# A change to a kernel

A Trainium2 kernel in raw Bass. Each change is traced through the code before it is run; then its result is given, and at the end why.

## The inputs

From the reference program:

~~~python
kernel_name = 'mk_seq_postln_d1_jaxref_r8_65a276'
~~~

The reference program's inputs, by name, type and shape:

~~~text
L0_attn_hidden: float32 [8, 256, 128]
L0_attn_W_in: float32 [128, 1028]
L0_attn_dt_bias: float32 [4]
L0_attn_A_log: float32 [4]
L0_attn_norm_weight: float32 [256]
L0_attn_W_out: float32 [256, 128]
L0_ffn_shared_w1: float32 [128, 512]
L0_ffn_shared_b1: float32 [512]
L0_ffn_shared_w2: float32 [512, 128]
L0_ffn_shared_b2: float32 [128]
L0_ffn_router_w: float32 [128, 8]
L0_ffn_router_b: float32 [8]
L0_ffn_exp_w1: float32 [8, 128, 512]
L0_ffn_exp_b1: float32 [8, 512]
L0_ffn_exp_w2: float32 [8, 512, 128]
L0_ffn_exp_b2: float32 [8, 128]
~~~

## The kernel

This version passes the check below. Parts that the changes do not touch are left out, as marked.

~~~python
from contextlib import ExitStack
import numpy as np
import concourse.bass as bass
from concourse import mybir
ALU = mybir.AluOpType
ACT = mybir.ActivationFunctionType
F32 = mybir.dt.float32
AX_X = mybir.AxisListType.X
P = 128
NSEQ, L = 8, 256
T = NSEQ * L
NT = T // P
H, HD = 4, 64
HALF = 32
DI = H * HD
FF, NE = 512, 8
FC = FF // P
CH = 512
NCH = T // CH
Z0, X0, B0, C0, DT0 = 0, DI, 2 * DI, 3 * DI, 4 * DI
RMS_EPS, LN_EPS = 1e-6, 1e-5
MAGIC = 12582912.0
TURN = 6.283185005187988
FAR = 1e30
def build(nc, hidden, w_in, w_dt, dt_bias, a_log, norm_w, w_out, inv_freq, w1, w2,
          router_w, router_b, comb_dram, out):
    ctx = ExitStack()
    with ctx:
        def sb(name, shape, dt=F32):
            return ctx.enter_context(nc.sbuf_tensor(name, shape, dt))
        def sem(name):
            return ctx.enter_context(nc.semaphore(name))
        hid = sb("hid", [P, NT, P])
# ... lines 34 to 43 left out
        ident = sb("ident", [P, P])
# ... lines 45 to 61 left out
        U = sb("U", [P, 4, L])
        V = sb("V", [P, 4, L])
        R = sb("R", [P, 4, L])
        Bm = sb("Bm", [P, H, 2, L])
        D = sb("D", [P, H, 3, P])
        E = sb("E", [P, H, 3, P])
# ... lines 68 to 71 left out
        ssq = sb("ssq", [P, 2])
        rms = sb("rms", [P, 2])
        yT = sb("yT", [P, 2, 2, P])
        x1p = sb("x1p", [P, 2, P])
        st = sb("st", [P, 2, 6])
        mv = sb("mv", [P, 2, 2])
        rstd = sb("rstd", [P, 2])
        x1 = sb("x1", [P, 2, P])
        x1Tb = sb("x1Tb", [P, L])
        x1T = sb("x1T", [P, T])
        logits = sb("logits", [P, NT, NE])
        rt = sb("rt", [P, 8, NT, NE])
        rs = sb("rs", [P, 8, NT])
        iota8 = sb("iota8", [P, NT, NE])
        combT = sb("combT", [P, P])
        w1r = sb("w1r", [P, 2, FF + FC + 1])
        w2r = sb("w2r", [P, 2, FC, P])
        tmp = sb("tmp", [P, 2, CH])
        fst = sb("fst", [P, 4, 6])
        fmv = sb("fmv", [P, 4, 2])
        frs = sb("frs", [P, 4])
        outb = sb("outb", [P, NT, P])
        cbc = [cosT, sinT]
        g = [sc1, sc2]
        acc = dt
        ps = ctx.enter_context(nc.psum_tensor("ps", [P, 8, 512], F32))
        Zb = ps[:, 0, :]
        BCb = ps[:, 1:3, :].rearrange("p a b -> p (a b)").rearrange("p (f t) -> p f t", t=L)
        S0b = ps[:, 3:5, :].rearrange("p a b -> p (a b)").rearrange("p (h t) -> p h t", t=L)
        S1b = ps[:, 5, :].rearrange("p (h t) -> p h t", t=P)
        Yb = ps[:, 6, :].rearrange("p (j f) -> p j f", j=2)
        Mb = ps[:, 7, :]
        dtb = ps[:, 4:8, :].rearrange("p a b -> p (a b)")
        s_hid = [sem(f"s_hid{q}") for q in range(4)]
# ... lines 106 to 150 left out
        s_yTc = sem("s_yTc")
        s_o = sem("s_o")
        s_x1p = sem("s_x1p")
        s_st = sem("s_st")
        s_mv = sem("s_mv")
        s_rstd = sem("s_rstd")
        s_x1 = sem("s_x1")
        s_x1T = sem("s_x1T")
        s_x1Tb = sem("s_x1Tb")
        s_x1Tc = sem("s_x1Tc")
        s_lg = sem("s_lg")
        s_lgc = sem("s_lgc")
        s_rt = sem("s_rt")
        s_rte = sem("s_rte")
        s_cT = sem("s_cT")
        s_cTc = sem("s_cTc")
        s_cd = sem("s_cd")
        s_cbc = [sem(f"s_cbc{q}") for q in range(2)]
        s_we = [sem(f"s_we{q}") for q in range(2)]
        s_h = sem("s_h")
        s_g = sem("s_g")
        s_O = sem("s_O")
        s_ob = sem("s_ob")
        s_acc = sem("s_acc")
        s_ft = sem("s_ft")
        s_fst = sem("s_fst")
        s_fmv = sem("s_fmv")
        s_frs = sem("s_frs")
        s_fin = sem("s_fin")
        s_out = sem("s_out")
        block = ctx.enter_context(nc.Block())
        NVEC = 8
        @block.sync
        def _(sp):
            hv = hidden.rearrange("(n p) d -> p n d", p=P)
            for q in range(4):
                sp.dma_start(hid[:, 4 * q:4 * q + 4, :], hv[:, 4 * q:4 * q + 4, :]).then_inc(s_hid[q], 16)
            def load_expert(e, slot):
                sp.dma_start(w1r[:, slot, :], w1[e]).then_inc(s_we[slot], 16)
                sp.dma_start(w2r[:, slot, :, :], w2[e].rearrange("(c p) d -> p c d", p=P)).then_inc(s_we[slot], 16)
            def load_combine(e, slot):
                src = comb_dram.rearrange("(n e) t -> e n t", e=NE)[e]
                sp.dma_start(cbc[slot][:, :].rearrange("p (n t) -> p n t", t=P),
                             src[None, :, :].broadcast_to([P, NT, P])).then_inc(s_cbc[slot], 16)
            load_expert(0, 0)
            load_expert(1, 1)
            sp.wait_ge(s_cTc, 1)
            sp.dma_start(comb_dram, combT[:, :]).then_inc(s_cd, 16)
            sp.wait_ge(s_cd, 16)
            load_combine(0, 0)
            load_combine(1, 1)
            with sp.Fori(1, NE // 2) as k:
                for slot in range(2):
                    sp.wait_ge(s_acc, 8 * k + 4 * slot - 4)
                    load_expert(2 * k + slot, slot)
                    load_combine(2 * k + slot, slot)
            sp.wait_ge(s_acc, 4 * (NE - 1))
            load_expert(NE, 0)
            ov = out.rearrange("(n p) d -> p n d", p=P)
            for c in range(NCH):
                sp.wait_ge(s_fin, 4 * (c + 1))
                sp.dma_start(ov[:, 4 * c:4 * c + 4, :], outb[:, 4 * c:4 * c + 4, :]).then_inc(s_out, 16)
            sp.wait_ge(s_out, 16 * NCH)
        @block.gpsimd
        def _(pool):
            gp = nc.gpsimd
            gp.memset(ident[:, :], 0.0).then_inc(s_cst, 1)
            gp.memset(sel[:, :, :], 0.0).then_inc(s_cst, 1)
            pool.wait_ge(s_cst, 2)
            gp.affine_select(out=ident[:, :], in_=ident[:, :], compare_op=ALU.not_equal, fill=1.0,
                             base=0, pattern=[[-1, P]], channel_multiplier=1).then_inc(s_id, 1)
            gp.affine_select(out=sel[:, :, :], in_=sel[:, :, :], compare_op=ALU.not_equal, fill=1.0,
                             base=0, pattern=[[-HALF, H], [0, P]], channel_multiplier=1).then_inc(s_id, 1)
            gp.memset(ones[:, :], 1.0).then_inc(s_cst, 1)
            gp.memset(half[:, :], -0.5).then_inc(s_cst, 1)
            gp.memset(epsr[:, :], RMS_EPS).then_inc(s_cst, 1)
            gp.memset(epsl[:, :], LN_EPS).then_inc(s_cst, 1)
            gp.memset(Bm[:, :, :, :], 0.0).then_inc(s_cst, 1)
            gp.iota(iota8[:, :, :], pattern=[[0, NT], [1, NE]], base=0, channel_multiplier=0,
                    allow_small_or_imprecise_dtypes=True).then_inc(s_cst, 1)
# ... lines 231 to 233 left out
            def rotate(b):
                pool.wait_ge(s_uv, 2 * b + 2)
                if not isinstance(b, int) or b > 0:
                    pool.wait_ge(s_S, b)
                    pool.wait_ge(s_bm, 4 * b)
                gp.tensor_tensor(R[:, 0::2, :], U[:, 0::2, :], V[:, 1::2, :], ALU.subtract).then_inc(s_rope, 1)
                gp.tensor_tensor(R[:, 1::2, :], V[:, 0::2, :], U[:, 1::2, :], ALU.add).then_inc(s_rope, 1)
            def distances(b):
                for j in range(2):
                    if j == 1:
                        pool.wait_ge(s_D, 2 * b + 2)
                    elif not isinstance(b, int) or b > 0:
                        pool.wait_ge(s_Em, 2 * b)
                    else:
                        pool.wait_ge(s_rat, 5)
                    gp.tensor_tensor(DI0[:, j, :, :], ident[:, :].rearrange("p (o t) -> p o t", o=1).broadcast_to([P, H, P]),
                                     nratio[:, bass.ds(2 * b + j, 1), :].rearrange("p o h -> p h o").broadcast_to([P, H, P]),
                                     ALU.mult).then_inc(s_di, 1)
                for j in range(2):
                    gp.affine_select(out=D[:, :, 2 * j, :], in_=D[:, :, 2 * j, :], compare_op=ALU.is_ge,
                                     fill=FAR, base=0, pattern=[[0, H], [1, P]],
                                     channel_multiplier=-1).then_inc(s_Dm, 1)
            def diagonal(b):
                pool.wait_ge(s_E, 4 * b + 4)
                pool.wait_ge(s_di, 2 * b + 2)
                for j in range(2):
                    gp.tensor_tensor(E[:, :, 2 * j, :], E[:, :, 2 * j, :], DI0[:, j, :, :],
                                     ALU.subtract).then_inc(s_Em, 1)
            def rms_rows(b):
                pool.wait_ge(s_ssq, 2 * b + 2)
                if not isinstance(b, int) or b > 0:
                    pool.wait_ge(s_x1p, 2 * b)
                gp.tensor_tensor(rms[:, :], ssq[:, :], epsr[:, :], ALU.add).then_inc(s_rm, 1)
                pool.wait_ge(s_rm, 2 * b + 1)
                gp.tensor_tensor(rms[:, :], rms[:, :], half[:, 0:2], ALU.pow).then_inc(s_rm, 1)
            def ln_rows(b):
                pool.wait_ge(s_mv, 2 * b + 2)
                if not isinstance(b, int) or b > 0:
                    pool.wait_ge(s_x1, 2 * b)
                gp.tensor_tensor(rstd[:, :], mv[:, :, 1], epsl[:, 0:2], ALU.add).then_inc(s_rstd, 1)
                pool.wait_ge(s_rstd, 2 * b + 1)
                gp.tensor_tensor(rstd[:, :], rstd[:, :], half[:, 0:2], ALU.pow).then_inc(s_rstd, 1)
            def step(k, now=True, nxt=True, last=True):
                if last:
                    rms_rows(k - 1)
                if now:
                    distances(k)
                if last:
                    ln_rows(k - 1)
                if now:
                    diagonal(k)
                if nxt:
                    rotate(k + 1)
            steps(pool, step)
            for c in range(NCH):
                pool.wait_ge(s_fmv, 4 * c + 4)
                if c > 0:
                    pool.wait_ge(s_fin, 4 * c)
                gp.tensor_tensor(frs[:, :], fmv[:, :, 1], epsl[:, :], ALU.add).then_inc(s_frs, 1)
                pool.wait_ge(s_frs, 2 * c + 1)
                gp.tensor_tensor(frs[:, :], frs[:, :], half[:, :], ALU.pow).then_inc(s_frs, 1)
        @block.scalar
        def _(act):
# ... lines 297 to 306 left out
            act.wait_ge(s_vec, 80)
            ac.activation(vecs[:, 8:12], vecs[:, 2:6], ACT.Exp).then_inc(s_A, 1)
            act.wait_ge(s_dtp, 4)
            ac.activation(sc1[:, :], dtb, ACT.Abs, bias=vecs[:, 0:1]).then_inc(s_abs, 1)
            act.wait_ge(s_abs, 1)
            ac.activation(sc2[:, :], sc1[:, :], ACT.Exp, scale=-1.0).then_inc(s_abs, 1)
            act.wait_ge(s_abs, 2)
            for q in range(4):
                ac.activation(sc2[:, q * 512:(q + 1) * 512], sc2[:, q * 512:(q + 1) * 512], ACT.Ln,
                              bias=1.0).then_inc(s_abs, 1)
            act.wait_ge(s_tab, 3)
            ac.activation(sinT[:, :], sc2[:, :], ACT.Sin, scale=-TURN).then_inc(s_sin, 1)
            ac.activation(cosT[:, :], sc2[:, :], ACT.Abs).then_inc(s_absr, 1)
            act.wait_ge(s_absr, 1)
            act.wait_ge(s_Aneg, 2)
            ac.activation(cosT[:, :], cosT[:, :], ACT.Sin, scale=-TURN, bias=vecs[:, 12:13]).then_inc(s_cos, 1)
            def next_tile(b):
                if not isinstance(b, int) or b > 0:
                    act.wait_ge(s_zx, 2 * b)
                    act.wait_ge(s_bc, b)
                ac.copy(hTb[:, :], hidT[:, bass.ts(b, L)]).then_inc(s_hTb, 1)
            def gate(b):
                for j in range(2):
                    act.wait_ge(s_zx, 2 * b + j + 1)
                    if not isinstance(b, int) or b > 0:
                        act.wait_ge(s_sz, 2 * b + j - 1)
                    ac.activation(th[:, j, :], Zb[:, 0:DI], ACT.Tanh, scale=0.5).then_inc(s_th, 1)
            def mask(b):
                act.wait_ge(s_rope, 2 * b + 2)
                if not isinstance(b, int) or b > 0:
                    act.wait_ge(s_S, b)
                else:
                    act.wait_ge(s_cst, 7)
                for h in range(H):
                    rows = slice(HALF * h, HALF * h + HALF)
                    ac.copy(Bm[rows, h, :, :], R[rows, 0:2, :]).then_inc(s_bm, 1)
            def exponentials(b):
                act.wait_ge(s_Dm, 2 * b + 2)
                if not isinstance(b, int) or b > 0:
                    act.wait_ge(s_P, 2 * b)
                for h in range(H):
                    ac.activation(E[:, h, :, :], D[:, h, :, :], ACT.Exp, scale=vecs[:, 2 + h:3 + h]).then_inc(s_E, 1)
            def squares(b):
                act.wait_ge(s_yg, b + 1)
                if not isinstance(b, int) or b > 0:
                    act.wait_ge(s_rm, 2 * b)
                for j in range(2):
                    ac.activation(sq[:, :], yg[:, j, :], ACT.Square, scale=DI ** -0.5, accum_out=ssq[:, j:j + 1]).then_inc(s_ssq, 1)
                    act.wait_ge(s_ssq, 2 * b + j + 1)
            def copy_yT(b):
                act.wait_ge(s_yT, b + 1)
                ac.copy(yT[:, :, :, :].rearrange("p j c t -> p (j c t)"), Mb).then_inc(s_yTc, 1)
            def copy_x1T(b):
                act.wait_ge(s_x1T, b + 1)
                ac.copy(x1Tb[:, :], Mb[:, 0:L]).then_inc(s_x1Tb, 1)
                act.wait_ge(s_x1Tb, b + 1)
                ac.copy(x1T[:, bass.ts(b, L)], x1Tb[:, :]).then_inc(s_x1Tc, 1)
            def step(k, now=True, nxt=True, last=True):
                if last:
                    squares(k - 1)
                    copy_yT(k - 1)
                if nxt:
                    next_tile(k + 1)
                    gate(k + 1)
                if now:
                    exponentials(k)
                if last:
                    copy_x1T(k - 1)
                if nxt:
                    mask(k + 1)
            steps(act, step)
            act.wait_ge(s_rt, 7)
            ac.activation(rt[:, 2, :, :], rt[:, 1, :, :], ACT.Exp).then_inc(s_rte, 1)
            def gelu(u, slot, par):
                for f in range(FC):
                    act.wait_ge(s_h, 4 * u + f + 1)
                    ac.activation(g[par][:, f * CH:(f + 1) * CH], ps[:, f, :], ACT.Gelu,
                                  bias=w1r[:, slot, FF + f:FF + f + 1]).then_inc(s_g, 1)
            with act.Fori(0, NE // 2) as k:
                for j in range(8):
                    gelu(8 * k + j, j // 4, j % 2)
            for j in range(4):
                gelu(4 * NE + j, 0, j % 2)
        @block.vector
        def _(dve):
            v = nc.vector
            for q in range(4):
                dve.wait_ge(s_hT, q + 1)
                v.tensor_copy(hidT[:, 512 * q:512 * q + 512], ps[:, q, :]).then_inc(s_hTc, 1)
            dve.wait_ge(s_vec, 80)
            dve.wait_ge(s_A, 1)
            v.tensor_scalar(vecs[:, 2:6], vecs[:, 8:12], -1.0, None, ALU.mult).then_inc(s_Aneg, 1)
            v.memset(vecs[:, 12:13], float(np.pi / 2)).then_inc(s_Aneg, 1)
            for c in range(2):
                v.tensor_scalar(wout[:, c, :], wout[:, c, :], vecs[:, 6 + c:7 + c], None, ALU.mult).then_inc(s_wo, 1)
            dve.wait_ge(s_abs, 1)
            v.tensor_scalar(dt[:, :], dtb, vecs[:, 0:1], 0.0, ALU.add, ALU.max).then_inc(s_mx, 1)
            dve.wait_ge(s_mx, 1)
            for q in range(4):
                dve.wait_ge(s_abs, 3 + q)
                w = slice(q * 512, (q + 1) * 512)
                v.tensor_tensor(dt[:, w], dt[:, w], sc2[:, w], ALU.add).then_inc(s_dt, 1)
            dve.wait_ge(s_cst, 3)
            for b in range(NSEQ):
                dve.wait_ge(s_dt, b // 2 + 1)
                w = slice(b * L, (b + 1) * L)
                v.tensor_tensor_scan(cum[:, w], ones[:, :], dt[:, w], 0.0, ALU.mult, ALU.add).then_inc(s_cum, 1)
            dve.wait_ge(s_cum, NSEQ)
            v.tensor_scalar(sinT[:, :], cum[:, :], vecs[:, 1:2], float(1 / (2 * np.pi)), ALU.mult, ALU.mult).then_inc(s_tab, 1)
            dve.wait_ge(s_tab, 1)
            v.tensor_scalar(cosT[:, :], sinT[:, :], MAGIC, None, ALU.add).then_inc(s_tab, 1)
            dve.wait_ge(s_tab, 2)
            v.scalar_tensor_tensor(out=sc2[:, :], in0=cosT[:, :], scalar=MAGIC, in1=sinT[:, :],
                                   op0=ALU.subtract, op1=ALU.subtract).then_inc(s_tab, 1)
            for n, dst in enumerate((cumK, dtK, gK)):
                for q in range(4):
                    dve.wait_ge(s_tk, 4 * n + q + 1)
                    v.tensor_copy(dst[:, 4 * q:4 * q + 4, :],
                                  ps[:, q, :].rearrange("p (n h i) -> p n h i", h=H, i=HALF)[:, :, :, 0]).then_inc(s_tkc, 1)
            dve.wait_ge(s_tkc, 12)
            v.tensor_scalar(gK[:, :, :], gK[:, :, :], 1e-30, None, ALU.max).then_inc(s_rat, 1)
            dve.wait_ge(s_rat, 1)
            v.tensor_scalar(gx[:, :, :], gK[:, :, :], 0.25, None, ALU.mult).then_inc(s_rat, 1)
# ... lines 430 to 434 left out
            def bcast(ap, n):
                return ap.rearrange("p o h -> p h o").broadcast_to([P, H, n])
# ... lines 437 to 449 left out
            def turn(b):
                dve.wait_ge(s_bc, b + 1)
                if not isinstance(b, int) or b > 0:
                    dve.wait_ge(s_rope, 2 * b)
                else:
                    dve.wait_ge(s_cos, 1)
                    dve.wait_ge(s_sin, 1)
                for tab, dst in ((cosT, U), (sinT, V)):
                    v.tensor_tensor(dst[:, :, :], BCb, tab[:, bass.ts(b, L)].rearrange("p (o t) -> p o t", o=1)
                                    .broadcast_to([P, 4, L]), ALU.mult).then_inc(s_uv, 1)
            def distances(b):
                dve.wait_ge(s_cb, b + 1)
                if not isinstance(b, int) or b > 0:
                    dve.wait_ge(s_E, 4 * b)
                v.tensor_tensor(D[:, :, 0:2, :].rearrange("p h a t -> p h (a t)"), BCb, bcast(cumK[:, bass.ds(2 * b, 1), :], L),
                                ALU.subtract).then_inc(s_D, 1)
                v.tensor_tensor(D[:, :, 2, :], BCb[:, :, P:L], bcast(cumK[:, bass.ds(2 * b + 1, 1), :], P),
                                ALU.subtract).then_inc(s_D, 1)
            def weigh(b):
                dve.wait_ge(s_S, b + 1)
                dve.wait_ge(s_Em, 2 * b + 2)
                if not isinstance(b, int) or b > 0:
                    dve.wait_ge(s_pv, b)
                v.tensor_tensor(Pm[:, :, 0:2, :].rearrange("p h a t -> p h (a t)"), S0b,
                                E[:, :, 0:2, :].rearrange("p h a t -> p h (a t)"), ALU.mult).then_inc(s_P, 1)
                v.tensor_tensor(Pm[:, :, 2, :], S1b, E[:, :, 2, :], ALU.mult).then_inc(s_P, 1)
            def gated(b):
                dve.wait_ge(s_pv, b + 1)
                dve.wait_ge(s_sz, 2 * b + 2)
                if not isinstance(b, int) or b > 0:
                    dve.wait_ge(s_yT, b)
                    dve.wait_ge(s_ssq, 2 * b)
                v.tensor_tensor(yg[:, :, :], Yb, szr[:, bass.ds(2 * (b % 2), 2), :], ALU.mult).then_inc(s_yg, 1)
            def norm(b):
                dve.wait_ge(s_o, b + 1)
                dve.wait_ge(s_rm, 2 * b + 2)
                for j in range(2):
                    v.scalar_tensor_tensor(out=x1p[:, j, :], in0=Mb[:, j * P:(j + 1) * P], scalar=rms[:, j:j + 1],
                                           in1=hid[:, bass.ds(2 * b + j, 1), :].rearrange("p o d -> p (o d)"),
                                           op0=ALU.mult, op1=ALU.add).then_inc(s_x1p, 1)
                for j in range(2):
                    dve.wait_ge(s_x1p, 2 * b + j + 1)
# ... lines 492 to 496 left out
            def norm_out(b):
                dve.wait_ge(s_rstd, 2 * b + 2)
                if not isinstance(b, int) or b > 0:
                    dve.wait_ge(s_x1T, b)
                for j in range(2):
                    v.tensor_scalar(x1[:, j, :], x1p[:, j, :], mv[:, j, 0:1], rstd[:, j:j + 1],
                                    ALU.subtract, ALU.mult).then_inc(s_x1, 1)
            def keep_logits(b):
                dve.wait_ge(s_lg, b + 1)
                v.tensor_tensor(logits[:, bass.ds(2 * b, 2), :], Mb[:, L:L + 2 * NE].rearrange("p (j e) -> p j e", j=2),
                                rb[:, :].rearrange("p (o e) -> p o e", o=1).broadcast_to([P, 2, NE]),
                                ALU.add).then_inc(s_lgc, 1)
            def step(k, now=True, nxt=True, last=True):
                if now:
                    distances(k)
                if nxt:
                    gate(k + 1)
                if last:
                    norm(k - 1)
                if now:
                    weigh(k)
                if last:
                    norm_out(k - 1)
                if nxt:
                    turn(k + 1)
                if last:
                    keep_logits(k - 1)
                if now:
                    gated(k)
            dve.wait_ge(s_rw, 32)
            steps(dve, step)
            n = [0]
            def did(ins):
                n[0] += 1
                ins.then_inc(s_rt, 1)
            def rowb(i):
                return rs[:, i, :].rearrange("p (n o) -> p n o", o=1).broadcast_to([P, NT, NE])
            dve.wait_ge(s_lgc, NSEQ)
            dve.wait_ge(s_cst, 8)
            v.tensor_reduce(rs[:, 0, :], logits[:, :, :], AX_X, ALU.max).then_inc(s_rt, 1)
            dve.wait_ge(s_rt, 1)
            v.tensor_tensor(rt[:, 1, :, :], logits[:, :, :], rowb(0), ALU.subtract).then_inc(s_rt, 1)
            dve.wait_ge(s_rt, 2)
            v.tensor_scalar(rt[:, 3, :, :], iota8[:, :, :], float(NE), None, ALU.subtract).then_inc(s_rt, 1)
            v.tensor_scalar(rt[:, 4, :, :], rt[:, 1, :, :], 0.0, None, ALU.is_equal).then_inc(s_rt, 1)
            dve.wait_ge(s_rt, 4)
            v.tensor_tensor(rt[:, 5, :, :], rt[:, 4, :, :], rt[:, 3, :, :], ALU.mult).then_inc(s_rt, 1)
            dve.wait_ge(s_rt, 5)
            v.tensor_reduce(rs[:, 1, :], rt[:, 5, :, :], AX_X, ALU.min).then_inc(s_rt, 1)
            dve.wait_ge(s_rt, 6)
            v.tensor_tensor(rt[:, 4, :, :], rt[:, 3, :, :], rowb(1), ALU.is_equal).then_inc(s_rt, 1)
            dve.wait_ge(s_rt, 7)
            v.scalar_tensor_tensor(out=rt[:, 5, :, :], in0=rt[:, 4, :, :], scalar=-3e38, in1=rt[:, 1, :, :],
                                   op0=ALU.mult, op1=ALU.add).then_inc(s_rt, 1)
            dve.wait_ge(s_rt, 8)
            v.tensor_reduce(rs[:, 2, :], rt[:, 5, :, :], AX_X, ALU.max).then_inc(s_rt, 1)
            dve.wait_ge(s_rt, 9)
            v.tensor_tensor(rt[:, 6, :, :], rt[:, 5, :, :], rowb(2), ALU.is_equal).then_inc(s_rt, 1)
            dve.wait_ge(s_rt, 10)
            v.tensor_tensor(rt[:, 6, :, :], rt[:, 6, :, :], rt[:, 3, :, :], ALU.mult).then_inc(s_rt, 1)
            dve.wait_ge(s_rt, 11)
            v.tensor_reduce(rs[:, 3, :], rt[:, 6, :, :], AX_X, ALU.min).then_inc(s_rt, 1)
            dve.wait_ge(s_rt, 12)
            v.tensor_tensor(rt[:, 6, :, :], rt[:, 3, :, :], rowb(3), ALU.is_equal).then_inc(s_rt, 1)
            dve.wait_ge(s_rt, 13)
            v.tensor_tensor(rt[:, 4, :, :], rt[:, 4, :, :], rt[:, 6, :, :], ALU.add).then_inc(s_rt, 1)
            dve.wait_ge(s_rte, 1)
            v.tensor_reduce(rs[:, 4, :], rt[:, 2, :, :], AX_X, ALU.add).then_inc(s_rt, 1)
            dve.wait_ge(s_rt, 15)
            v.reciprocal(rs[:, 5, :], rs[:, 4, :]).then_inc(s_rt, 1)
            v.tensor_tensor(rt[:, 4, :, :], rt[:, 4, :, :], rt[:, 2, :, :], ALU.mult).then_inc(s_rt, 1)
            dve.wait_ge(s_rt, 17)
            v.tensor_tensor(rt[:, 4, :, :], rt[:, 4, :, :], rowb(5), ALU.mult).then_inc(s_rt, 1)
            dve.wait_ge(s_rt, 18)
            v.tensor_reduce(rs[:, 6, :], rt[:, 4, :, :], AX_X, ALU.add).then_inc(s_rt, 1)
            dve.wait_ge(s_rt, 19)
            v.tensor_scalar(rs[:, 6, :], rs[:, 6, :], 1e-9, None, ALU.add).then_inc(s_rt, 1)
            dve.wait_ge(s_rt, 20)
            v.reciprocal(rs[:, 7, :], rs[:, 6, :]).then_inc(s_rt, 1)
            dve.wait_ge(s_rt, 21)
            v.tensor_tensor(rt[:, 7, :, :], rt[:, 4, :, :], rowb(7), ALU.mult).then_inc(s_rt, 1)
            dve.wait_ge(s_cT, 1)
            v.tensor_copy(combT[:, :], ps[:, 6, 0:P]).then_inc(s_cTc, 1)
            dve.wait_ge(s_x1Tc, NSEQ)
            v.tensor_copy(acc[:, :], x1T[:, :]).then_inc(s_ob, 2)
            dve.wait_ge(s_ob, 2)
            def add_unit(u, k, slot, c, first):
                w = slice(c * CH, (c + 1) * CH)
                if c == 0:
                    dve.wait_ge(s_cbc[slot], 16 * k + 16)
                dve.wait_ge(s_O, u + 1)
                v.scalar_tensor_tensor(out=tmp[:, c % 2, :], in0=ps[:, 4 + c % 2, :], scalar=w1r[:, slot, FF + FC:FF + FC + 1],
                                       in1=cbc[slot][:, w], op0=ALU.add, op1=ALU.mult).then_inc(s_ob, 1)
                dve.wait_ge(s_ob, u + 3)
                v.tensor_tensor(acc[:, w], acc[:, w], tmp[:, c % 2, :], ALU.add).then_inc(s_acc, 1)
            with dve.Fori(0, NE // 2) as k:
                for j in range(8):
                    add_unit(8 * k + j, k, j // 4, j % 4, False)
            def finish(c):
                for q in range(4):
                    dve.wait_ge(s_ft, c + 1)
                    v.bn_stats(fst[:, q, :], ps[:, 6 + c % 2, q * P:(q + 1) * P]).then_inc(s_fst, 1)
                for q in range(4):
                    dve.wait_ge(s_fst, 4 * c + q + 1)
                    v.bn_aggr(fmv[:, q, :], fst[:, q, :]).then_inc(s_fmv, 1)
                dve.wait_ge(s_frs, 2 * c + 2)
                for q in range(4):
                    v.tensor_scalar(outb[:, 4 * c + q, :], ps[:, 6 + c % 2, q * P:(q + 1) * P], fmv[:, q, 0:1],
                                    frs[:, q:q + 1], ALU.subtract, ALU.mult).then_inc(s_fin, 1)
            for c in range(NCH):
                w = slice(c * CH, (c + 1) * CH)
                u = 4 * NE + c
                dve.wait_ge(s_O, u + 1)
                v.scalar_tensor_tensor(out=acc[:, w], in0=ps[:, 4 + c % 2, :], scalar=w1r[:, 0, FF + FC:FF + FC + 1],
                                       in1=acc[:, w], op0=ALU.add, op1=ALU.add).then_inc(s_acc, 1)
                if c > 0:
                    finish(c - 1)
            finish(NCH - 1)
        @block.tensor
        def _(pe):
            te = nc.tensor
            pe.wait_ge(s_id, 1)
            for q in range(4):
                pe.wait_ge(s_hid[q], 16)
# ... lines 621 to 624 left out
            for q in range(4):
                pe.wait_ge(s_hTc, q + 1)
                te.matmul(ps[:, 4 + q, :], wdt[:, :], hidT[:, 512 * q:512 * q + 512], start=True,
                          stop=True).then_inc(s_dtp, 1)
            for n, src in enumerate((cum, dt, sc1)):
                if n == 0:
                    pe.wait_ge(s_cum, NSEQ)
                if n == 2:
                    pe.wait_ge(s_gs, 2)
# ... lines 634 to 640 left out
            def spread(b):
                pe.wait_ge(s_uv, 2 * b + 2)
                for h in range(H):
                    m = te.matmul(BCb[:, h, :], sel[:, h, :], cum[:, bass.ts(b, L)], start=True, stop=True)
                m.then_inc(s_cb, 1)
            def scores(b):
                pe.wait_ge(s_bm, 4 * b + 4)
                pe.wait_ge(s_rope, 2 * b + 2)
                if not isinstance(b, int) or b > 0:
                    pe.wait_ge(s_P, 2 * b)
                for h in range(H):
                    for e in range(2):
                        te.matmul(S0b[:, h, :], Bm[:, h, e, 0:P], R[:, 2 + e, :], start=(e == 0), stop=(e == 1))
                for h in range(H):
                    for e in range(2):
                        m = te.matmul(S1b[:, h, :], Bm[:, h, e, P:L], R[:, 2 + e, P:L], start=(e == 0), stop=(e == 1))
                m.then_inc(s_S, 1)
            def project_zx(b):
                pe.wait_ge(s_hTb, b + 1)
                for j in range(2):
                    if not isinstance(b, int) or b > 0 or j > 0:
                        pe.wait_ge(s_sz, 2 * b + j)
                    te.matmul(Zb, hTb[:, j * P:(j + 1) * P], win[:, Z0:B0], start=True, stop=True).then_inc(s_zx, 1)
            def project_bc(b):
                if not isinstance(b, int) or b > 0:
                    pe.wait_ge(s_D, 2 * b)
                for n, c0 in enumerate((B0, B0 + 1, C0, C0 + 1)):
                    m = te.matmul(BCb[:, n, :], win[:, c0:c0 + DI - 1:2], hTb[:, :], start=True, stop=True)
                m.then_inc(s_bc, 1)
# ... lines 670 to 683 left out
            def turn_y(b):
                pe.wait_ge(s_yg, b + 1)
                if not isinstance(b, int) or b > 0:
                    pe.wait_ge(s_lgc, b)
                for j in range(2):
                    for c in range(2):
                        n = 2 * j + c
                        m = te.transpose(Mb[:, n * P:(n + 1) * P], yg[:, j, c * P:(c + 1) * P], ident[:, :])
                m.then_inc(s_yT, 1)
            def project_out(b):
                pe.wait_ge(s_yTc, b + 1)
                if isinstance(b, int) and b == 0:
                    pe.wait_ge(s_wo, 2)
                for j in range(2):
                    for c in range(2):
                        m = te.matmul(Mb[:, j * P:(j + 1) * P], yT[:, j, c, :], wout[:, c, :], start=(c == 0), stop=(c == 1))
                m.then_inc(s_o, 1)
            def turn_x1(b):
                pe.wait_ge(s_x1, 2 * b + 2)
                for j in range(2):
                    m = te.transpose(Mb[:, j * P:(j + 1) * P], x1[:, j, :], ident[:, :])
                m.then_inc(s_x1T, 1)
            def route(b):
                pe.wait_ge(s_x1Tb, b + 1)
                for j in range(2):
                    m = te.matmul(Mb[:, L + j * NE:L + (j + 1) * NE], x1Tb[:, j * P:(j + 1) * P], rw[:, :], start=True, stop=True)
                m.then_inc(s_lg, 1)
            def step(k, now=True, nxt=True, last=True):
                if last:
                    turn_y(k - 1)
                if now:
                    spread(k)
                if last:
                    project_out(k - 1)
                if nxt:
                    project_zx(k + 1)
                if now:
                    scores(k)
                if last:
                    turn_x1(k - 1)
                if nxt:
                    project_bc(k + 1)
                if last:
                    route(k - 1)
                if now:
                    values(k)
            pe.wait_ge(s_id, 2)
            pe.wait_ge(s_rw, 32)
            pe.wait_ge(s_tkc, 12)
            pe.wait_ge(s_mx, 1)
            steps(pe, step)
            pe.wait_ge(s_rt, 22)
            te.transpose(ps[:, 6, 0:P], rt[:, 7, :, :].rearrange("p n e -> p (n e)"), ident[:, :]).then_inc(s_cT, 1)
            pe.wait_ge(s_ob, 2)
            def first(u, slot, count, c, start):
                if c == 0:
                    pe.wait_ge(s_we[slot], count)
                for f in range(FC):
                    if not start:
                        pe.wait_ge(s_g, 4 * u + f - 3)
                    te.matmul(ps[:, f, :], w1r[:, slot, f * P:(f + 1) * P], x1T[:, c * CH:(c + 1) * CH],
                              start=True, stop=True).then_inc(s_h, 1)
            def second(u, slot, par):
                pe.wait_ge(s_ob, u + 1)
                for f in range(FC):
                    pe.wait_ge(s_g, 4 * u + f + 1)
                    m = te.matmul(ps[:, 4 + par, :], w2r[:, slot, f, :], g[par][:, f * CH:(f + 1) * CH],
                                  start=(f == 0), stop=(f == FC - 1))
                m.then_inc(s_O, 1)
            first(0, 0, 32, 0, True)
            with pe.Fori(0, NE // 2) as k:
                for j in range(8):
                    n = j + 1
                    first(8 * k + n, n // 4 % 2, 32 * k + 32 * (1 + n // 8), n % 4, False)
                    second(8 * k + j, j // 4, j % 2)
            def turn_out(c):
                pe.wait_ge(s_acc, 4 * NE + c + 1)
                if c >= 2:
                    pe.wait_ge(s_fin, 4 * (c - 1))
                for q in range(4):
                    t0 = c * CH + q * P
                    m = te.transpose(ps[:, 6 + c % 2, q * P:(q + 1) * P], acc[:, t0:t0 + P], ident[:, :])
                m.then_inc(s_ft, 1)
            for c in range(NCH):
                if c + 1 < NCH:
                    first(4 * NE + c + 1, 0, 0, c + 1, False)
                if c < 2:
                    pe.wait_ge(s_ob, 4 * NE + c + 1)
                else:
                    pe.wait_ge(s_acc, 4 * NE + c - 1)
                for f in range(FC):
                    pe.wait_ge(s_g, 4 * (4 * NE + c) + f + 1)
                    m = te.matmul(ps[:, 4 + c % 2, :], w2r[:, 0, f, :], g[c % 2][:, f * CH:(f + 1) * CH],
                                  start=(f == 0), stop=(f == FC - 1))
                m.then_inc(s_O, 1)
                if c > 0:
                    turn_out(c - 1)
            turn_out(NCH - 1)
def steps(engine, step):
    step(-1, now=False, last=False)
    step(0, last=False)
    with engine.Fori(1, NSEQ - 1) as k:
        step(k)
    step(NSEQ - 1, nxt=False)
    step(NSEQ, now=False, nxt=False)
def kernel(**inputs):
# ... lines 790 to 796 left out
    arrays = {
# ... lines 798 to 804 left out
        "inv_freq": np.tile(inv, H).reshape(P, 1),
# ... lines 806 to 815 left out
    for name, x in arrays.items():
        x = np.ascontiguousarray(x)
        feed[f"in_{name}"] = x
        args.append(nc.dram_tensor(f"in_{name}", x.shape, mybir.dt.from_np(x.dtype), kind="ExternalInput").ap())
    comb = nc.dram_tensor("comb_dram", (NT * NE, P), F32, kind="Internal").ap()
    out = nc.dram_tensor("out_0", (T, P), F32, kind="ExternalOutput").ap()
# ... lines 822 to 825 left out
~~~

## The check

Each version is built for the chip and then run in the instruction-level simulator with its race detector on. The run must end, and the outputs must be finite and agree with the reference within bounds. A version can fail by a data race, a semaphore race, a deadlock, NaN or inf, wrong values, a read of memory that it has not written, or a refusal by the build. The simulator fills memory that was never written with NaN and refuses most reads of bytes that still belong to an earlier tile.

## Change 1, to the kernel above

~~~diff
--- before.py
+++ after.py
@@ -5,6 +5,7 @@
 ALU = mybir.AluOpType
 ACT = mybir.ActivationFunctionType
 F32 = mybir.dt.float32
+F16 = mybir.dt.float16
 AX_X = mybir.AxisListType.X
 P = 128
 NSEQ, L = 8, 256
@@ -21,6 +22,7 @@
 RMS_EPS, LN_EPS = 1e-6, 1e-5
 MAGIC = 12582912.0
 TURN = 6.283185005187988
+WS = 256.0
 FAR = 1e30
 def build(nc, hidden, w_in, w_dt, dt_bias, a_log, norm_w, w_out, inv_freq, w1, w2,
           router_w, router_b, comb_dram, out):
@@ -78,14 +80,23 @@
         rstd = sb("rstd", [P, 2])
         x1 = sb("x1", [P, 2, P])
         x1Tb = sb("x1Tb", [P, L])
-        x1T = sb("x1T", [P, T])
+        acc = sb("acc", [P, T])
+        x1h = sb("x1h", [P, T], F16)
+        x1l = sb("x1l", [P, T], F16)
         logits = sb("logits", [P, NT, NE])
         rt = sb("rt", [P, 8, NT, NE])
         rs = sb("rs", [P, 8, NT])
         iota8 = sb("iota8", [P, NT, NE])
         combT = sb("combT", [P, P])
         w1r = sb("w1r", [P, 2, FF + FC + 1])
-        w2r = sb("w2r", [P, 2, FC, P])
+        w2r = sb("w2r", [P, 2, FC * P])
+        b2s = sb("b2s", [P, 2])
+        w1h = sb("w1h", [P, 2, FF], F16)
+        w1l = sb("w1l", [P, 2, FF], F16)
+        w2h = sb("w2h", [P, 2, FC * P], F16)
+        w2l = sb("w2l", [P, 2, FC * P], F16)
+        gh = sb("gh", [P, 2, FC * CH], F16)
+        gl = sb("gl", [P, 2, FC * CH], F16)
         tmp = sb("tmp", [P, 2, CH])
         fst = sb("fst", [P, 4, 6])
         fmv = sb("fmv", [P, 4, 2])
@@ -93,7 +104,6 @@
         outb = sb("outb", [P, NT, P])
         cbc = [cosT, sinT]
         g = [sc1, sc2]
-        acc = dt
         ps = ctx.enter_context(nc.psum_tensor("ps", [P, 8, 512], F32))
         Zb = ps[:, 0, :]
         BCb = ps[:, 1:3, :].rearrange("p a b -> p (a b)").rearrange("p (f t) -> p f t", t=L)
@@ -157,7 +167,9 @@
         s_x1 = sem("s_x1")
         s_x1T = sem("s_x1T")
         s_x1Tb = sem("s_x1Tb")
-        s_x1Tc = sem("s_x1Tc")
+        s_x1a = sem("s_x1a")
+        s_x1h = sem("s_x1h")
+        s_x1l = sem("s_x1l")
         s_lg = sem("s_lg")
         s_lgc = sem("s_lgc")
         s_rt = sem("s_rt")
@@ -169,6 +181,10 @@
         s_we = [sem(f"s_we{q}") for q in range(2)]
         s_h = sem("s_h")
         s_g = sem("s_g")
+        s_gh = sem("s_gh")
+        s_gl = sem("s_gl")
+        s_wh = sem("s_wh")
+        s_wl = sem("s_wl")
         s_O = sem("s_O")
         s_ob = sem("s_ob")
         s_acc = sem("s_acc")
@@ -187,7 +203,7 @@
                 sp.dma_start(hid[:, 4 * q:4 * q + 4, :], hv[:, 4 * q:4 * q + 4, :]).then_inc(s_hid[q], 16)
             def load_expert(e, slot):
                 sp.dma_start(w1r[:, slot, :], w1[e]).then_inc(s_we[slot], 16)
-                sp.dma_start(w2r[:, slot, :, :], w2[e].rearrange("(c p) d -> p c d", p=P)).then_inc(s_we[slot], 16)
+                sp.dma_start(w2r[:, slot, :].rearrange("p (c d) -> p c d", c=FC), w2[e].rearrange("(c p) d -> p c d", p=P)).then_inc(s_we[slot], 16)
             def load_combine(e, slot):
                 src = comb_dram.rearrange("(n e) t -> e n t", e=NE)[e]
                 sp.dma_start(cbc[slot][:, :].rearrange("p (n t) -> p n t", t=P),
@@ -273,6 +289,9 @@
                 gp.tensor_tensor(rstd[:, :], mv[:, :, 1], epsl[:, 0:2], ALU.add).then_inc(s_rstd, 1)
                 pool.wait_ge(s_rstd, 2 * b + 1)
                 gp.tensor_tensor(rstd[:, :], rstd[:, :], half[:, 0:2], ALU.pow).then_inc(s_rstd, 1)
+            def low_part(b):
+                pool.wait_ge(s_x1h, b + 1)
+                gp.tensor_tensor(x1l[:, bass.ts(b, L)], x1Tb[:, :], x1h[:, bass.ts(b, L)], ALU.subtract).then_inc(s_x1l, 1)
             def step(k, now=True, nxt=True, last=True):
                 if last:
                     rms_rows(k - 1)
@@ -284,6 +303,8 @@
                     diagonal(k)
                 if nxt:
                     rotate(k + 1)
+                if last:
+                    low_part(k - 1)
             steps(pool, step)
             for c in range(NCH):
                 pool.wait_ge(s_fmv, 4 * c + 4)
@@ -358,9 +379,12 @@
                 ac.copy(yT[:, :, :, :].rearrange("p j c t -> p (j c t)"), Mb).then_inc(s_yTc, 1)
             def copy_x1T(b):
                 act.wait_ge(s_x1T, b + 1)
+                if not isinstance(b, int) or b > 0:
+                    act.wait_ge(s_x1l, b)
                 ac.copy(x1Tb[:, :], Mb[:, 0:L]).then_inc(s_x1Tb, 1)
                 act.wait_ge(s_x1Tb, b + 1)
-                ac.copy(x1T[:, bass.ts(b, L)], x1Tb[:, :]).then_inc(s_x1Tc, 1)
+                ac.copy(x1h[:, bass.ts(b, L)], x1Tb[:, :]).then_inc(s_x1h, 1)
+                ac.copy(acc[:, bass.ts(b, L)], x1Tb[:, :]).then_inc(s_x1a, 1)
             def step(k, now=True, nxt=True, last=True):
                 if last:
                     squares(k - 1)
@@ -375,16 +399,40 @@
                 if nxt:
                     mask(k + 1)
             steps(act, step)
+            def split_high(e, slot, count):
+                act.wait_ge(s_we[slot], count)
+                if not isinstance(e, int) or e > 1:
+                    act.wait_ge(s_O, 4 * e - 4)
+                ac.mul(w1h[:, slot, :], w1r[:, slot, 0:FF], WS).then_inc(s_wh, 1)
+                ac.mul(w2h[:, slot, :], w2r[:, slot, :], WS).then_inc(s_wh, 1)
+            split_high(0, 0, 32)
+            split_high(1, 1, 32)
             act.wait_ge(s_rt, 7)
             ac.activation(rt[:, 2, :, :], rt[:, 1, :, :], ACT.Exp).then_inc(s_rte, 1)
-            def gelu(u, slot, par):
+            def gelu(u, slot, par, first=False):
                 for f in range(FC):
+                    if not first and f == 0:
+                        act.wait_ge(s_gl, 2 * u - 2)
                     act.wait_ge(s_h, 4 * u + f + 1)
-                    ac.activation(g[par][:, f * CH:(f + 1) * CH], ps[:, f, :], ACT.Gelu,
+                    ac.activation(g[par][:, f * CH:(f + 1) * CH], ps[:, f, :], ACT.Gelu, scale=1.0 / WS,
                                   bias=w1r[:, slot, FF + f:FF + f + 1]).then_inc(s_g, 1)
-            with act.Fori(0, NE // 2) as k:
+                for q in range(2):
+                    if not first and q == 0:
+                        act.wait_ge(s_O, u - 1)
+                    act.wait_ge(s_g, 4 * u + 2 * q + 2)
+                    w = slice(2 * q * CH, 2 * (q + 1) * CH)
+                    ac.copy(gh[:, par, w], g[par][:, w]).then_inc(s_gh, 1)
+            for j in range(8):
+                gelu(j, j // 4, j % 2, first=j < 2)
+                if j == 5:
+                    split_high(2, 0, 64)
+            with act.Fori(1, NE // 2) as k:
                 for j in range(8):
                     gelu(8 * k + j, j // 4, j % 2)
+                    if j == 1:
+                        split_high(2 * k + 1, 1, 32 * k + 32)
+                    if j == 5:
+                        split_high(2 * k + 2, 0, 32 * k + 64)
             for j in range(4):
                 gelu(4 * NE + j, 0, j % 2)
         @block.vector
@@ -525,6 +573,16 @@
                     gated(k)
             dve.wait_ge(s_rw, 32)
             steps(dve, step)
+            def split_low(e, slot):
+                dve.wait_ge(s_wh, 2 * e + 2)
+                if not isinstance(e, int) or e > 1:
+                    dve.wait_ge(s_O, 4 * e - 4)
+                for lo, hi, raw in ((w1l, w1h, w1r), (w2l, w2h, w2r)):
+                    v.scalar_tensor_tensor(out=lo[:, slot, :], in0=raw[:, slot, 0:FF], scalar=WS, in1=hi[:, slot, :],
+                                           op0=ALU.mult, op1=ALU.subtract).then_inc(s_wl, 1)
+                v.tensor_scalar(b2s[:, slot:slot + 1], w1r[:, slot, FF + FC:FF + FC + 1], WS, None, ALU.mult).then_inc(s_wl, 1)
+            split_low(0, 0)
+            split_low(1, 1)
             n = [0]
             def did(ins):
                 n[0] += 1
@@ -576,22 +634,42 @@
             dve.wait_ge(s_rt, 21)
             v.tensor_tensor(rt[:, 7, :, :], rt[:, 4, :, :], rowb(7), ALU.mult).then_inc(s_rt, 1)
             dve.wait_ge(s_cT, 1)
-            v.tensor_copy(combT[:, :], ps[:, 6, 0:P]).then_inc(s_cTc, 1)
-            dve.wait_ge(s_x1Tc, NSEQ)
-            v.tensor_copy(acc[:, :], x1T[:, :]).then_inc(s_ob, 2)
-            dve.wait_ge(s_ob, 2)
-            def add_unit(u, k, slot, c, first):
+            v.tensor_scalar(combT[:, :], ps[:, 6, 0:P], 1.0 / WS, None, ALU.mult).then_inc(s_cTc, 1)
+            def low(u, par, first=False):
+                for q in range(2):
+                    if not first and q == 0:
+                        dve.wait_ge(s_O, u - 1)
+                    dve.wait_ge(s_gh, 2 * u + q + 1)
+                    w = slice(2 * q * CH, 2 * (q + 1) * CH)
+                    v.tensor_tensor(gl[:, par, w], g[par][:, w], gh[:, par, w], ALU.subtract).then_inc(s_gl, 1)
+            def add_unit(u, e, slot, c, count=None):
                 w = slice(c * CH, (c + 1) * CH)
                 if c == 0:
-                    dve.wait_ge(s_cbc[slot], 16 * k + 16)
+                    dve.wait_ge(s_cbc[slot], count)
+                    dve.wait_ge(s_wl, 3 * e + 3)
                 dve.wait_ge(s_O, u + 1)
-                v.scalar_tensor_tensor(out=tmp[:, c % 2, :], in0=ps[:, 4 + c % 2, :], scalar=w1r[:, slot, FF + FC:FF + FC + 1],
+                v.scalar_tensor_tensor(out=tmp[:, c % 2, :], in0=ps[:, 4 + c % 2, :], scalar=b2s[:, slot:slot + 1],
                                        in1=cbc[slot][:, w], op0=ALU.add, op1=ALU.mult).then_inc(s_ob, 1)
                 dve.wait_ge(s_ob, u + 3)
                 v.tensor_tensor(acc[:, w], acc[:, w], tmp[:, c % 2, :], ALU.add).then_inc(s_acc, 1)
-            with dve.Fori(0, NE // 2) as k:
+            v.memset(tmp[:, :, :], 0.0).then_inc(s_ob, 2)
+            dve.wait_ge(s_ob, 2)
+            dve.wait_ge(s_x1a, NSEQ)
+            low(0, 0, first=True)
+            low(1, 1, first=True)
+            for j in range(8):
+                add_unit(j, j // 4, j // 4, j % 4, 16)
+                if j == 5:
+                    split_low(2, 0)
+                low(j + 2, j % 2)
+            with dve.Fori(1, NE // 2) as k:
                 for j in range(8):
-                    add_unit(8 * k + j, k, j // 4, j % 4, False)
+                    add_unit(8 * k + j, 2 * k + j // 4, j // 4, j % 4, 16 * k + 16)
+                    if j == 1:
+                        split_low(2 * k + 1, 1)
+                    if j == 5:
+                        split_low(2 * k + 2, 0)
+                    low(8 * k + j + 2, j % 2)
             def finish(c):
                 for q in range(4):
                     dve.wait_ge(s_ft, c + 1)
@@ -603,12 +681,18 @@
                 for q in range(4):
                     v.tensor_scalar(outb[:, 4 * c + q, :], ps[:, 6 + c % 2, q * P:(q + 1) * P], fmv[:, q, 0:1],
                                     frs[:, q:q + 1], ALU.subtract, ALU.mult).then_inc(s_fin, 1)
+            dve.wait_ge(s_wl, 3 * NE + 3)
+            dve.wait_ge(s_acc, 4 * NE)
+            v.tensor_scalar(acc[:, :], acc[:, :], w1r[:, 0, FF + FC:FF + FC + 1], None, ALU.add).then_inc(s_acc, 1)
             for c in range(NCH):
                 w = slice(c * CH, (c + 1) * CH)
                 u = 4 * NE + c
                 dve.wait_ge(s_O, u + 1)
-                v.scalar_tensor_tensor(out=acc[:, w], in0=ps[:, 4 + c % 2, :], scalar=w1r[:, 0, FF + FC:FF + FC + 1],
-                                       in1=acc[:, w], op0=ALU.add, op1=ALU.add).then_inc(s_acc, 1)
+                dve.wait_ge(s_acc, 4 * NE + 1)
+                v.scalar_tensor_tensor(out=acc[:, w], in0=ps[:, 4 + c % 2, :], scalar=1.0 / WS,
+                                       in1=acc[:, w], op0=ALU.mult, op1=ALU.add).then_inc(s_acc, 1)
+                if c + 2 < NCH:
+                    low(u + 2, c % 2)
                 if c > 0:
                     finish(c - 1)
             finish(NCH - 1)
@@ -732,32 +816,41 @@
             pe.wait_ge(s_tkc, 12)
             pe.wait_ge(s_mx, 1)
             steps(pe, step)
-            pe.wait_ge(s_rt, 22)
-            te.transpose(ps[:, 6, 0:P], rt[:, 7, :, :].rearrange("p n e -> p (n e)"), ident[:, :]).then_inc(s_cT, 1)
-            pe.wait_ge(s_ob, 2)
-            def first(u, slot, count, c, start):
+            def product(bank, ah, al, bh, bl, start, stop):
+                te.matmul(bank, ah, bh, start=start, stop=False)
+                te.matmul(bank, ah, bl, start=False, stop=False)
+                return te.matmul(bank, al, bh, start=False, stop=stop)
+            def first(u, e, slot, c, start=False):
                 if c == 0:
-                    pe.wait_ge(s_we[slot], count)
+                    pe.wait_ge(s_wl, 3 * e + 3)
+                w = slice(c * CH, (c + 1) * CH)
                 for f in range(FC):
                     if not start:
                         pe.wait_ge(s_g, 4 * u + f - 3)
-                    te.matmul(ps[:, f, :], w1r[:, slot, f * P:(f + 1) * P], x1T[:, c * CH:(c + 1) * CH],
-                              start=True, stop=True).then_inc(s_h, 1)
+                    fs = slice(f * P, (f + 1) * P)
+                    product(ps[:, f, :], w1h[:, slot, fs], w1l[:, slot, fs], x1h[:, w], x1l[:, w],
+                            True, True).then_inc(s_h, 1)
             def second(u, slot, par):
-                pe.wait_ge(s_ob, u + 1)
                 for f in range(FC):
-                    pe.wait_ge(s_g, 4 * u + f + 1)
-                    m = te.matmul(ps[:, 4 + par, :], w2r[:, slot, f, :], g[par][:, f * CH:(f + 1) * CH],
-                                  start=(f == 0), stop=(f == FC - 1))
+                    if f % 2 == 0:
+                        pe.wait_ge(s_gl, 2 * u + f // 2 + 1)
+                    fs, gs = slice(f * P, (f + 1) * P), slice(f * CH, (f + 1) * CH)
+                    m = product(ps[:, 4 + par, :], w2h[:, slot, fs], w2l[:, slot, fs], gh[:, par, gs], gl[:, par, gs],
+                                f == 0, f == FC - 1)
                 m.then_inc(s_O, 1)
-            first(0, 0, 32, 0, True)
+            pe.wait_ge(s_x1l, NSEQ)
+            first(0, 0, 0, 0, start=True)
+            first(1, 0, 0, 1)
+            pe.wait_ge(s_rt, 22)
+            te.transpose(ps[:, 6, 0:P], rt[:, 7, :, :].rearrange("p n e -> p (n e)"), ident[:, :]).then_inc(s_cT, 1)
             with pe.Fori(0, NE // 2) as k:
                 for j in range(8):
-                    n = j + 1
-                    first(8 * k + n, n // 4 % 2, 32 * k + 32 * (1 + n // 8), n % 4, False)
+                    n = j + 2
+                    first(8 * k + n, 2 * k + n // 4, n // 4 % 2, n % 4)
+                    pe.wait_ge(s_ob, 8 * k + j + 1)
                     second(8 * k + j, j // 4, j % 2)
             def turn_out(c):
-                pe.wait_ge(s_acc, 4 * NE + c + 1)
+                pe.wait_ge(s_acc, 4 * NE + c + 2)
                 if c >= 2:
                     pe.wait_ge(s_fin, 4 * (c - 1))
                 for q in range(4):
@@ -765,17 +858,13 @@
                     m = te.transpose(ps[:, 6 + c % 2, q * P:(q + 1) * P], acc[:, t0:t0 + P], ident[:, :])
                 m.then_inc(s_ft, 1)
             for c in range(NCH):
-                if c + 1 < NCH:
-                    first(4 * NE + c + 1, 0, 0, c + 1, False)
+                if c + 2 < NCH:
+                    first(4 * NE + c + 2, NE, 0, c + 2)
                 if c < 2:
                     pe.wait_ge(s_ob, 4 * NE + c + 1)
                 else:
-                    pe.wait_ge(s_acc, 4 * NE + c - 1)
-                for f in range(FC):
-                    pe.wait_ge(s_g, 4 * (4 * NE + c) + f + 1)
-                    m = te.matmul(ps[:, 4 + c % 2, :], w2r[:, 0, f, :], g[c % 2][:, f * CH:(f + 1) * CH],
-                                  start=(f == 0), stop=(f == FC - 1))
-                m.then_inc(s_O, 1)
+                    pe.wait_ge(s_acc, 4 * NE + c)
+                second(4 * NE + c, 0, c % 2)
                 if c > 0:
                     turn_out(c - 1)
             turn_out(NCH - 1)
~~~

### Trace

1. The hunks, in order.
 - Constants: `F16`, `WS = 256.0`.
 - SBUF: `x1T` goes; `acc`, `x1h`, `x1l`, `b2s`, `w1h/w1l/w2h/w2l`, `gh/gl` arrive; `w2r` becomes [P,2,512]; `acc` stops aliasing `dt`.
 - Semaphores: `s_x1Tc` goes; `s_x1a`, `s_x1h`, `s_x1l`, `s_gh`, `s_gl`, `s_wh`, `s_wl` arrive.
 - SP: view of the `w2r` destination.
 - Pool: `low_part`, last in `step`.
 - ACT: `copy_x1T` writes `x1h` and `acc`; `split_high`; `gelu` scaled, with `gh` copies; trip 0 unrolled.
 - DVE: `split_low`, scaled `combT`, `low`, `memset(tmp)`, new `add_unit`, bias pre-add, scaled last sum.
 - PE: `product`, two units of lead, banks 0-3 used before the bank 6 transpose, shifted epilogue counts.

2. Space. Removed: 8 KiB. Added: `acc` 8, `x1h/x1l` 8, four weight halves 8, `gh/gl` 16 KiB, `b2s` 8 bytes. Net 32 KiB plus 8 bytes. The complete total cannot be formed from the print; the printed tiles and those whose shapes follow from use come to roughly 196 KiB of the 208 or so that the Trainium skill's SBUF page leaves, and the unseen ones appear small. No refusal is shown.

3. Can Pool's `low_part` block the pipeline? At step k=1 it waits `s_x1h >= 1`, raised by ACT's `copy_x1T(0)`. That needs `s_x1T >= 1`, from PE's `turn_x1(0)`, behind `scores(1)`. `scores(1)` needs only mask(1) and rotate(1), made in step 0. ACT reaches the copy after `exponentials(1)`, fed by Pool's `distances(1)`, already issued. `low_part` stands after `rotate(2)`, so ACT's `mask(2)` is supplied first. The last call, step 8, brings `s_x1l` to 8. There is no cycle.

4. `x1Tb` has a new reader on Pool. `copy_x1T(b)` waits `s_x1l >= b`, hence `low_part(b-1)` is done. `low_part(b)` waits `s_x1h >= b+1`, and that ACT copy followed `act.wait_ge(s_x1Tb, b + 1)`. Both sides are ordered. `acc` pieces are covered by `dve.wait_ge(s_x1a, NSEQ)`.

5. PE now writes banks 0-3 before the router finishes. Are old readers gone? `pe.wait_ge(s_x1l, NSEQ)` follows x1T(7), x1(7), rstd, x1p(7), o(7), yT(7) and yg(7). `gated(7)` waited `s_sz >= 16`, so bank 0 was gated. Pool's mask waited `s_D >= 16`, so banks 1-2 were read, and `weigh(7)` read bank 3 before `norm(7)` on the in-order DVE. `keep_logits(7)` touches bank 7 only. The four banks are free.

6. Start-up order. ACT does `split_high(0)`, `split_high(1)` (`s_wh`=4) on its own, then waits `s_rt >= 7`. DVE does both `split_low` calls (`s_wl`=6), then the router. PE: `first(0)` waits `s_wl >= 3`; `first(1)` waits `s_g >= 1..4`, from gelu(0), which needs only `s_rt` 7 and `s_h`. Then the transpose raises `s_cT`; DVE passes and runs `low(0)`, `low(1)`. ACT's gelu(0) and gelu(1) skip the `s_gl` and `s_O` waits by `first=j < 2`, so nothing circles.

7. Buffer reuse, u=2. gelu(2) overwrites g[0] after `s_gl >= 2`, that is low(0), which itself waited for the gh(0) copies. gh[0] is rewritten after `s_O >= 1`, second(0). gl[0] likewise. In general `2*u-2` is the count after low(u-2) and `u-1` the count after second(u-2). At u=35 these are 68 and 34, low(33) and second(33).

8. PSUM reuse. `first(u)` into bank f waits `4u+f-3`, equal to gelu(u-1)'s read of that bank. `second(u)` waits `s_ob >= u+1`; add_unit(u-2) gives u+1 because the memset contributed 2. u=0 needs 1 and gets it from the memset. Each waits for the exact last reader.

9. Deadlock with two units of lead, middle trip u=12 (k=1, j=4). PE `first(14)` needs gelu(13), which needs low(11) (after add_unit(9)) and, for its gh, second(11). Both are earlier in their queues. `second(12)` needs low(12), after add_unit(10), needing second(10). Progress holds.

10. Weight slots. e=2: SP loads slot 0 after `s_acc >= 4`, and all gelu biases and raw reads of expert 0 are behind it. `split_high(2,0,64)` sits after gelu(5), waits 64 and `s_O >= 4`, covering all four seconds of expert 0. `split_low(2,0)` after add_unit(5) waits `s_wh >= 6`. PE needs `s_wl >= 9` at first(8), j=6; second(5) is already issued, so add_unit(5) can finish.
 e=3: first(12) needs 12, at k=1 j=2; `split_low(3,1)` follows add_unit(9), whose second(9) was issued at j=1. SP's load needs `s_acc >= 8`.
 e=8: count 32*3+64=160, five loads into slot 0, issued at `s_acc >= 28`; ACT is after gelu(29), DVE after add_unit(29), PE needs it at first(32), j=6. Each closes.

11. Semaphore race on `s_we`? Two DMAs share it, but only full totals (32, 64, ... 160) are waited on. The next load in a slot follows an `s_acc` value that depends on ACT having passed the earlier total, so no later increment can fill an earlier wait. The others are raised by one engine each. `s_cbc` counts 16k+16 match the loads per slot.

12. `b2s[slot]` is rewritten at e=2 after add_unit(5), whereas expert 0's last use was add_unit(3), earlier on DVE with its semaphore waited. `add_unit` at c=0 waits `s_wl >= 3e+3`, already issued: e=3 is written at j=1, used at j=4.

13. Epilogue counts. After the loops `s_acc`=32, `s_ob`=34. Pre-add makes 33, sum c makes 34+c. PE waits `s_ob` 33, 34 for c=0,1; for c=2,3 `s_acc` 34, 35, the sums that last read banks 4 and 5. `turn_out(c)` waits 34+c. low(34) needs gh(34), from first(34), issued before second(32); its s_O 33 is second(32). low(35) needs first(35), issued at c=1 before second(33). `finish(0)` then waits turn_out(0), after second(33). No circle, and low(32), low(33) come from k=3, j=6 and 7.

14. Arithmetic. First layer gives 256·w1·x; gelu scales by 1/256 and adds the raw bias. Expert sum: (256·y + 256·b2)·comb/256, as intended. Shared expert: acc + b2, then plus ps/256, correct. The dropped low×low term is about 2^-22 relative. LayerNorm outputs are small, and weights overflow fp16 only above 255. Routing still uses fp32 `x1Tb`. The transposed combine is scaled once.

15. Flags and operands. `product` starts on its first matmul only, and `second` starts only at f=0; no other group is open in bank 4 or 5. Each matmul is 128×128 fp16 by 128×512 fp16, one bank of fp32. GpSimd operands are all SBUF. VectorE takes one PSUM tensor at most. The fp16 outputs are elementwise SBUF writes, not reductions. `w2r` has 512 columns per slot, so `raw[:, slot, 0:FF]` spans it exactly.

16. Left-out lines (gate, values, part of norm) are not altered by the diff. The riskiest new access is overwriting `w1h/w2h` in place while PE may still read them; `act.wait_ge(s_O, 4 * e - 4)` closes it, and its twin on DVE closes the low halves. No fault survived the trace; residual doubt is the unseen SBUF total and fp16 tolerance. The forecast is a pass.

Verdict before the run: it passes the check (chance of passing: 88 in 100).

### Result

The version passed the check.

## Why change 1 passed

A near version deadlocked:

~~~text
DeadlockException: Deadlock detected!
simulate(): machine quiescent with 62 timeline(s) still parked — deadlock:
  core 0 I-1309: parked on SemWait { wait: SyncWait { sync_type: semaphore, id: 165, ant_name: Some("s_cT"), wait_mode: sem_ge_imm, wait_value: Some(1), wait_reg: None }, receive_overhead_ns: 7 }
  core 0 I-2095: parked on SemWait { wait: SyncWait { sync_type: semaphore, id: 177, ant_name: Some("s_wl"), wait_mode: sem_ge_imm, wait_value: Some(3), wait_reg: None }, receive_overhead_ns: 29 }
[cut]
~~~

From that version to this one (the hunks that bear on the fault; 2 others are left out):

~~~diff
--- before.py
+++ after.py
@@ -400,6 +400,4 @@
                     mask(k + 1)
             steps(act, step)
-            act.wait_ge(s_rt, 7)
-            ac.activation(rt[:, 2, :, :], rt[:, 1, :, :], ACT.Exp).then_inc(s_rte, 1)
             def split_high(e, slot, count):
                 act.wait_ge(s_we[slot], count)
@@ -408,4 +406,8 @@
                 ac.mul(w1h[:, slot, :], w1r[:, slot, 0:FF], WS).then_inc(s_wh, 1)
                 ac.mul(w2h[:, slot, :], w2r[:, slot, :], WS).then_inc(s_wh, 1)
+            split_high(0, 0, 32)
+            split_high(1, 1, 32)
+            act.wait_ge(s_rt, 7)
+            ac.activation(rt[:, 2, :, :], rt[:, 1, :, :], ACT.Exp).then_inc(s_rte, 1)
             def gelu(u, slot, par, first=False):
                 for f in range(FC):
@@ -421,6 +423,4 @@
                     w = slice(2 * q * CH, 2 * (q + 1) * CH)
                     ac.copy(gh[:, par, w], g[par][:, w]).then_inc(s_gh, 1)
-            split_high(0, 0, 32)
-            split_high(1, 1, 32)
             for j in range(8):
                 gelu(j, j // 4, j % 2, first=j < 2)
@@ -574,4 +574,14 @@
             dve.wait_ge(s_rw, 32)
             steps(dve, step)
+            def split_low(e, slot):
+                dve.wait_ge(s_wh, 2 * e + 2)
+                if not isinstance(e, int) or e > 1:
+                    dve.wait_ge(s_O, 4 * e - 4)
+                for lo, hi, raw in ((w1l, w1h, w1r), (w2l, w2h, w2r)):
+                    v.scalar_tensor_tensor(out=lo[:, slot, :], in0=raw[:, slot, 0:FF], scalar=WS, in1=hi[:, slot, :],
+                                           op0=ALU.mult, op1=ALU.subtract).then_inc(s_wl, 1)
+                v.tensor_scalar(b2s[:, slot:slot + 1], w1r[:, slot, FF + FC:FF + FC + 1], WS, None, ALU.mult).then_inc(s_wl, 1)
+            split_low(0, 0)
+            split_low(1, 1)
             n = [0]
             def did(ins):
@@ -626,12 +636,4 @@
             dve.wait_ge(s_cT, 1)
             v.tensor_scalar(combT[:, :], ps[:, 6, 0:P], 1.0 / WS, None, ALU.mult).then_inc(s_cTc, 1)
-            def split_low(e, slot, count, skip=False):
-                dve.wait_ge(s_wh, 2 * e + 2)
-                if not isinstance(e, int) or e > 1:
-                    dve.wait_ge(s_O, 4 * e - 4)
-                for lo, hi, raw in ((w1l, w1h, w1r), (w2l, w2h, w2r)):
-                    v.scalar_tensor_tensor(out=lo[:, slot, :], in0=raw[:, slot, 0:FF], scalar=WS, in1=hi[:, slot, :],
-                                           op0=ALU.mult, op1=ALU.subtract).then_inc(s_wl, 1)
-                v.tensor_scalar(b2s[:, slot:slot + 1], w1r[:, slot, FF + FC:FF + FC + 1], WS, None, ALU.mult).then_inc(s_wl, 1)
             def low(u, par, first=False):
                 for q in range(2):
@@ -651,6 +653,4 @@
                 dve.wait_ge(s_ob, u + 3)
                 v.tensor_tensor(acc[:, w], acc[:, w], tmp[:, c % 2, :], ALU.add).then_inc(s_acc, 1)
-            split_low(0, 0, 32)
-            split_low(1, 1, 32)
             v.memset(tmp[:, :, :], 0.0).then_inc(s_ob, 2)
             dve.wait_ge(s_ob, 2)
~~~

The easiest place to break is the start-up ring between PE and DVE. PE runs `first(0, 0, 0, 0, start=True)`, which waits `s_wl >= 3`, ahead of the transpose that raises `s_cT`. DVE waits `dve.wait_ge(s_cT, 1)` before it copies `combT`. The rule comes from the code: everything `s_wl >= 3` needs must stand before DVE's `s_cT` wait. Here `split_low(0, 0)` and `split_low(1, 1)` follow `steps(dve, step)`, so `s_wl` reaches 6 before the router starts.

In the near version both calls stood after `dve.wait_ge(s_cT, 1)`. Its message shows the two waits, `s_cT` at 1 and `s_wl` at 3; it names no engines, but in the printed code they can only be DVE's wait and the one in PE's `first(0)`, since the other wait for `s_wl` at 3, in DVE's `add_unit`, stands behind DVE's `s_cT` wait. Each stood in front of the other's increment.

Moving the DVE calls alone would close another ring. `split_low(0, 0)` waits `s_wh >= 2`, and the near version's ACT issued `split_high` only after `act.wait_ge(s_rt, 7)`, an amount the later DVE router raises. The passing version therefore also puts `split_high` before that wait. That half-moved form was not run.

On a chip. No chip run of this version is shown, and a pass in the simulator leaves that open.

The trace in hindsight. The forecast was right. Step 6 decided it: it walked ACT's `s_wh`=4, DVE's `s_wl`=6, then PE's `first(0)`, the transpose and `s_cT` in queue order.

Step 3 is false where it says "`scores(1)` needs only mask(1) and rotate(1)". `scores(1)` also runs `pe.wait_ge(s_P, 2 * b)`, so it needs `s_P >= 2` from `weigh(0)`. That comes from DVE's step 0, so no ring follows.

Step 2's total of roughly 196 KiB was a guess over left-out tiles, and step 5 leaned on the left-out `gate`. The result settles the doubts on SBUF space and on fp16 tolerance for these inputs.

To carry over. When PE work is hoisted ahead of a transpose that another engine waits for, check that the producers of each wait in the hoisted work stand before that engine's wait, and then repeat the check for the waits of the moved producers.
